# A change to a kernel

A Trainium2 kernel in raw Bass. Each change is traced through the code before it is run; then its result is given, and at the end why.

## The inputs

From the reference program:

~~~python
kernel_name = 'mk_gnn_resnorm_d4_gnn_r64_e3e996'
~~~

The reference program's inputs, by name, type and shape:

~~~text
x: float32 [100000, 16]
src: int32 [50000]
dst: int32 [50000]
edge_attr_16: float32 [50000, 16]
edge_type_8: int32 [50000]
L0_gnn_W_msg: float32 [16, 256]
L0_gnn_b_msg: float32 [256]
L0_gnn_W_attn: float32 [16, 256]
L0_gnn_b_attn: float32 [256]
L1_gnn_W_tp: float32 [16, 16, 16]
L1_gnn_weight: float32 [16, 16]
L1_gnn_bias: float32 [16]
L2_gnn_eps1: float32 []
L2_gnn_w1a: float32 [16, 16]
L2_gnn_b1a: float32 [16]
L2_gnn_w1b: float32 [16, 16]
L2_gnn_b1b: float32 [16]
L2_gnn_eps2: float32 []
L2_gnn_w2a: float32 [16, 16]
L2_gnn_b2a: float32 [16]
L2_gnn_w2b: float32 [16, 16]
L2_gnn_b2b: float32 [16]
L3_gnn_edge_emb: float32 [8, 256]
L3_gnn_w_ih: float32 [48, 16]
L3_gnn_w_hh: float32 [48, 16]
L3_gnn_b_ih: float32 [48]
L3_gnn_b_hh: float32 [48]
~~~

## The kernel

This version passes the check below. Parts that the changes do not touch are left out, as marked.

~~~python
from contextlib import ExitStack
import concourse.bass as bass
from concourse import mybir
FP32 = mybir.dt.float32
BF16 = mybir.dt.bfloat16
I32 = mybir.dt.int32
FP16 = mybir.dt.float16
ALU = mybir.AluOpType
ACT = mybir.ActivationFunctionType
AX = mybir.AxisListType.X
P = 128
F = 16
N_NODES = 100000
N_EDGES = 50000
TYPES = 8
SLOTS = 56
NODE_TILE = P * SLOTS
NODE_TILES = -(-N_NODES // NODE_TILE)
NP = NODE_TILES * NODE_TILE
PACK = P // F
PACKS = SLOTS // PACK
W = SLOTS * F
ET = 512
TILES = -(-N_EDGES // ET)
EP = TILES * ET
SUB = ET // P
# ... lines 27 to 34 left out
SG = 8
# ... lines 36 to 41 left out
LOOP_FROM, LOOP_TO, DEPTH = 6, TILES - 4, 5
# ... lines 43 to 56 left out
def build_program(nc, x, ef, wlog, repcon, src_t, dst_t, next_t, src_row, dst_row, prev_row, type_row, first_row,
                  const, par, par16, block_node, out):
    assert EP % G == 0 and GROUPS % 2 == 0 and TILES % 2 == 0 and NODE_TILES % 2 == 0
    ctx = ExitStack()
    with ctx:
        def sb(name, shape, dt=FP32):
            return ctx.enter_context(nc.sbuf_tensor(name, shape, dt))
# ... lines 64 to 120 left out
        xidx = sb("xidx", [P, 2 * SUB], I32)
        fidx = [sb(f"fidx{b}", [P, SUB], I32) for b in range(2)]
        xg = sb("xg", [P, 2 * SUB, F])
        xq = sb("xq", [P, 2 * SUB, PARTS, F])
# ... lines 125 to 128 left out
        hS, ww, lnd, inv = halves[0:4]
        e1, rat = halves[4:6], halves[6:8]
        LONG = CH * (ET + 1)
        longs = [arena[:, 8 * UNIT + k * LONG:8 * UNIT + (k + 1) * LONG] for k in range(9)]
        uu, dd, den, num = (longs[2 * k:2 * k + 2] for k in range(4))
        qq = longs[8]
        by_half = lambda t: t.rearrange("p (h e) -> p h e", h=CH)
        body = lambda t: by_half(t)[:, :, 1:ET + 1]
        lead = lambda t: by_half(t)[:, :, 0:1]
        final = lambda t: by_half(t)[:, :, ET:ET + 1]
        at_mx = (N_UNITS - 2) * UNIT
        mx = [arena[:, at_mx + b * (UNIT + 2):at_mx + (b + 1) * (UNIT + 2)].rearrange("p (h e) -> p h e", h=CH)
              for b in range(2)]
        fts = [sb(f"fts{b}", [P, SUB * F]) for b in range(2)]
        kcol = [sb(f"kcol{b}", [P, GJ], I32) for b in range(2)]
        kcf = [sb(f"kcf{b}", [P, GJ]) for b in range(2)]
        cnt = [sb(f"cnt{b}", [P, GJ]) for b in range(2)]
        kdf = sb("kdf", [P, GJ])
        kmd = sb("kmd", [P, GJ])
        sidx = [sb(f"sidx{b}", [P, GJ], I32) for b in range(2)]
        y_last = [sb(f"y_last{b}", [P, P]) for b in range(2)]
        cmb = [sb(f"cmb{b}", [P, GJ, F]) for b in range(2)]
        xin = [sb(f"xin{b}", [P, W]) for b in range(2)]
        ain = [sb(f"ain{b}", [P, W]) for b in range(2)]
        yout = [sb(f"yout{b}", [P, W]) for b in range(2)]
        vv = sb("vv", [P, W])
        xm = sb("xm", [P, W])
        st = sb("st", [P, 6, SLOTS])
        eps_col = sb("eps_col", [P, 1])
        wbk = [sb(f"wb{k}", [P, 4 * F * F]) for k in range(2)]
        bd = [sb(f"bd{k}", [P, P]) for k in range(4)]
        bdg = [sb(f"bdg{k}", [P, 4 * P]) for k in range(2)]
        bgate = sb("bgate", [P, 4, F])
        flat = lambda t: t.rearrange("p a b -> p (a b)")
        tile_of = lambda k: spare[k][:, 0:W]
        krow = [t[:, 0:G].bitcast(I32) for t in ain]
        eqm = [t[:, 0:G] for t in yout]
        y_sum = extra[:, 0:COLS * F]
        red = [extra[:, COLS * F + b * SG * F:COLS * F + (b + 1) * SG * F] for b in range(2)]
        turned_oneh, xblk = ([spare[2 * k + b] for b in range(2)] for k in range(2))
        masked = spare[4]
        rel_row = [spare[5 + b][:, 0:UNIT // 2].bitcast(BF16) for b in range(2)]
# ... lines 171 to 177 stand in the diff
        sq_first = extra[:, 7 * UNIT:7 * UNIT + W]
        rin = [edge_in[:, b * 2 * ET:b * 2 * ET + W] for b in range(2)]
        zz, yy, yT, hT, ex, zc = (tile_of(k) for k in range(3, 9))
        gate_set = [extra[:, 0:4 * UNIT], arena[:, (N_ACC + 1) * UNIT:(N_ACC + 5) * UNIT]]
        gates = [[t[:, a * UNIT:a * UNIT + W] for a in range(4)] for t in gate_set]
        rh, nn, zx = (tile_of(k) for k in (14, 11, 12))
        m_turned, x_turned = [tile_of(13), hT], [yT, rin[0]]
        sT = [spare[4][:, 0:P], spare[4][:, P:2 * P]]
        prod = [spare[5][:, 0:512], spare[5][:, 512:1024]]
        raw, pool_prod = ([spare[a][:, 0:512], spare[a][:, 512:1024], spare[8][:, 512 * k:512 * (k + 1)]]
                          for k, a in enumerate((6, 7)))
# ... lines 189 to 194 stand in the diff
        k_same, k_far, k_m, k_idx = (sem(n) for n in ("k_same", "k_far", "k_m", "k_idx"))
        tables_out, next_in = sem("tables_out"), sem("next_in")
        w_tp, w_made, w_bias = sem("w_tp"), sem("w_made"), sem("w_bias")
        main_in = pair("main_in")
        fidx_made, xidx_made, x_gathered = sem("fidx_made"), sem("xidx_made"), sem("x_gathered")
        xT_ps, xT_sb, h_ps, h_sb, wa_ps, wm_ps = (sem(n) for n in ("xT_ps", "xT_sb", "h_ps", "h_sb", "wa_ps", "wm_ps"))
        e2_done, m_first, m_done, e1_done, w_done, r_done, p_first, q_first = (
            sem(n) for n in ("e2_done", "m_first", "m_done", "e1_done", "w_done", "r_done", "p_first", "q_first"))
        p_done, c_done, q_done, den_done, num_done, ln_done, inv_done, rat_done = (
            sem(n) for n in ("p_done", "c_done", "q_done", "den_done", "num_done", "ln_done", "inv_done", "rat_done"))
        x_cast, split_done, casts = sem("x_cast"), sem("split_done"), sem("casts")
        ft_ps, ft_sb = sem("ft_ps"), sem("ft_sb")
        ft_scattered = pair("ft_scattered")
        sum_in, rel_in, added = pair("sum_in"), pair("rel_in"), [sem(f"added{k}") for k in range(TABLES)]
        y_zero, blk_done, turned_done, expand_ps, masked_done, red_done, y_done_all = (
            sem(n) for n in ("y_zero", "blk_done", "turned_done", "expand_ps", "masked_done", "red_done", "y_done_all"))
        first_in, row_made, counted, v_shift, v_ones, v_n, v_t, v_b, v_idx = (
            sem(n) for n in ("first_in", "row_made", "counted", "v_shift", "v_ones", "v_n", "v_t", "v_b", "v_idx"))
        v_rows, v_rel, v_cast, v_turned, v_off, slots_done, offs_in, src_in, type_in = (
            sem(n) for n in ("v_rows", "v_rel", "v_cast", "v_turned", "v_off", "slots_done", "offs_in",
                             "src_in", "type_in"))
        d_gathered = [sem(f"d_gathered{q}") for q in range(QUEUE)]
        picked, tiles_ready, io_done, mask_done, y_copied = (
            sem(n) for n in ("picked", "tiles_ready", "io_done", "mask_done", "y_copied"))
        oneh_done, placed_done, slot_ps, acc_done = (
            sem(n) for n in ("oneh_done", "placed_done", "slot_ps", "acc_done"))
        kcf_done, eq_done, kdf_done, kmd_done, sidx_done, comb_ps, comb_sb = (
            sem(n) for n in ("kcf_done", "eq_done", "kdf_done", "kmd_done", "sidx_done", "comb_ps", "comb_sb"))
        tmask_done, zt_done, ztT_ps, ztT_sb, ym_ps, msg_done = (
            sem(n) for n in ("tmask_done", "zt_done", "ztT_ps", "ztT_sb", "ym_ps", "msg_done"))
        ACC_ZEROS = 1
        POOL_FROM = TILE_GROUPS + 1
        TYPES_DONE = TILE_GROUPS + TILE_GROUPS % 2
        def slot_sums(k, n):
            if k < DST_PASSES - 1:
                return ps[0] if n % 2 else ps[2]
            return ps[0] if n > TYPES_DONE and n % 2 else ps[2]
        node_in, late_in, stored = pair("node_in"), pair("late_in"), pair("stored")
        v_done, s_own, s_xm, s_sq, s_ln, s_sd, y_done = (
            sem(n) for n in ("v_done", "s_own", "s_xm", "s_sq", "s_ln", "s_sd", "y_done"))
        b_tps, b_tsb, b_ps, b_pool, b_z, b_zb = (
            sem(n) for n in ("b_tps", "b_tsb", "b_ps", "b_pool", "b_z", "b_zb"))
# ... lines 237 to 239 left out
        l_max, l_zc, l_ex, l_se, l_ln, l_t = (sem(n) for n in ("l_max", "l_zc", "l_ex", "l_se", "l_ln", "l_t"))
        u_tps, u_tsb, u_ps, u_g, u_sig, u_rh, u_in, u_n, u_zx, u_zd = (
            sem(n) for n in ("u_tps", "u_tsb", "u_ps", "u_g", "u_sig", "u_rh", "u_in", "u_n", "u_zx", "u_zd"))
# ... lines 243 to 252 left out
        def tiles_for(n):
            return min(-(-SG * (n + 1) // PACKS), NODE_TILES)
# ... lines 255 to 270 left out
        NODE_HALF = NODE_TILES // 2
        def node_steps(eng, step, peeled=1):
            step(0, 0)
            step(0, 1)
            with eng.Fori(1, NODE_HALF - peeled) as i:
                step(i, 0)
                step(i, 1)
            for k in range(NODE_HALF - peeled, NODE_HALF):
                step(k, 0)
                step(k, 1)
        def softmax_steps(eng, step):
            steps(eng, step, 0, LOOP_FROM, LOOP_TO, TILES + DEPTH)
# ... lines 283 to 286 left out
        def rows(table, i, c):
            return table[ntile(2 * i + c), :].rearrange("(g p j) f -> p g (j f)", g=PACKS, p=P)
        def tiled(buf):
            return buf.rearrange("p (g q) -> p g q", g=PACKS)
# ... lines 291 to 307 left out
        node_loads = [[(xin, x), (ain, ft_t)], [(xin, sums[0]), (ain, sums[1]), (rin, sums[2])], [(xin, x2_t)],
                      [(xin, h_t)], [(ain, x3_t)]]
        late_loads = {3: (ain, x2_t), 4: (xin, x3_t)}
        node_store = [None, x2_t, h_t, x3_t, out]
        loads_before = [sum(len(n) for n in node_loads[:k]) * NODE_HALF for k in range(NODE_PHASES + 1)]
        def node_count(ph, i, c):
            return NODE_TILES * ph + 2 * i + c
# ... lines 315 to 318 left out
        def wait_late(eng, ph, i, c):
            eng.wait_ge(late_in[c], 16 * i + 16 * (NODE_HALF * (ph - 3) + 1))
        def wait_loaded(eng, ph, i, c):
            eng.wait_ge(node_in[c % 2], 16 * loads_before[ph] + 16 * len(node_loads[ph]) * (nth(i, c) + 1))
        @block.sync
        def _(sp):
            def wait(sem_, value):
                sp.wait_ge(sem_, value)
                if not static(value):
                    sp.nop(nofuse=True)
# ... lines 329 to 340 left out
            for q in range(SQ):
                sp.dma_start(growt[0:TILES, q * P:(q + 1) * P].bitcast(I32),
                             type_row.rearrange("(q t e) -> q t e", q=SQ, e=P)[q]).then_inc(type_in, 16)
            wait(zero_made, 2)
            wait(k_far, 1)
            sp.dma_start(far_row[0:EP].rearrange("(p c) -> p c", p=P), kt).then_inc(tables_out, 16)
            sp.dma_start(far_row[EP:EP + 1].rearrange("(a n) -> a n", a=1), zero[0:1, 0:1]).then_inc(tables_out, 16)
            wait(row_made, 1)
            sp.dma_start(slot_rows, sl_row[:, :]).then_inc(tables_out, 16)
            wait(tables_out, 48)
            sp.dma_start(offs[:, :], slot_rows.rearrange("(b a) p -> b (a p)", b=1)).then_inc(offs_in, 16)
            wait(v_cast, 4)
            sp.dma_start(rel_t.rearrange("(q p) e -> p q e", p=P), rel_b.rearrange("p (q e) -> p q e", q=SQ)
                         ).then_inc(tables_out, 16)
            def load_step(i, c):
                if inside(i, c, TILES):
                    b = c % 2
                    if later(i, c, 2):
                        wait(wm_ps, 2 * i + c - 1)
                        wait(m_done, 2 * i + c - 1)
# ... lines 361 to 363 left out
                if static(i):
                    for t in range(3 * c, min(3 * c + 3, NODE_TILES)):
                        sp.dma_start(rows(ft_t, 0, t), tiled(zero[:, :])).then_inc(ft_zero, 16)
                if not static(i) and c == 0:
                    for k in range(TABLES):
                        sp.dma_start(sums[k][bass.ds((i - LOOP_FROM // 2) * CLEAR_ROWS, CLEAR_ROWS), :]
                                     .rearrange("(p k) f -> p (k f)", p=P), zero[:, 0:CLEAR_SLOTS * F]
                                     ).then_inc(sums_zero, 16)
            softmax_steps(sp, load_step)
            def node_stage(ph):
                def load_one(i, c, buf, table, done):
                    sp.dma_start(tiled(buf[c][:, :]), rows(table, i, c)).then_inc(done[c], 16)
                def load(i, c):
                    for buf, table in node_loads[ph]:
                        load_one(i, c, buf, table, node_in)
                def load_late(i, c):
                    if ph in late_loads:
                        load_one(i, c, *late_loads[ph], late_in)
                def free(i, c):
                    if ph == 4:
                        wait(u_tps, 2 * i + c + 1)
                    else:
                        wait(g_y, NODE_TILES * (ph - 2) + 2 * i + c + 1)
                def step(i, c):
                    d = (c + 1) % 2
                    i1 = i + (c + 1) // 2
                    if ph >= 2 and inside(i, c + 3, NODE_TILES):
                        free(i1, d)
                        load(i1 + 1, d)
                    wait(y_done, node_count(ph, i, c) + 1)
                    if ph:
                        sp.dma_start(rows(node_store[ph], i, c), tiled(yout[c][:, :])).then_inc(stored[c], 16)
                    if inside(i, c + 2, NODE_TILES):
                        if ph < 2:
                            load(i + 1, c)
                        load_late(i + 1, c)
                for c in range(2):
                    load(0, c)
                    load_late(0, c)
                if ph >= 2:
                    sum_by_destination(ph - 2)
                    free(0, 0)
                    load(1, 0)
                node_steps(sp, step, peeled=2)
                for c in range(2):
# ... lines 409 to 418 stand in the diff
                        return
                    b = c % 2
                    if later(i, c, 2):
                        wait(sidx_done, 2 * i + c - 1)
                    cols = bass.ds((2 * i + c) * GJ, GJ)
                    sp.dma_start(kcol[b][:, :], key_t[:, cols]).then_inc(sum_in[b], 16)
                    sp.dma_start(krow[b], key_row[bass.ds((2 * i + c) * G, G)].rearrange("(a n) -> a n", a=1)
                                 .broadcast_to((P, G))).then_inc(sum_in[b], 16)
                def load_rel(i, c):
                    if not inside(i, c, SLOT_GROUPS):
                        return
                    if later(i, c, 2):
                        wait(turned_done, 2 * i + c - 1)
                    sp.dma_start(rel_row[c % 2], rel_t[bass.ds((2 * i + c) * SG, SG), :]
                                 .rearrange("(a s) e -> a (s e)", a=1).broadcast_to((P, SG * P))
                                 ).then_inc(rel_in[c % 2], 16)
# ... lines 435 to 444 stand in the diff
                    load_nodes(t + 2)
                    if t == 0:
                        load_rel(0, 2)
                        issued = 3
                    for n in first_tile_with(1, t):
                        load_rel(0, n + 3)
                        issued = n + 4
                    if t >= NODE_TILES - 2:
                        load_keys(0, t - NODE_TILES + 2)
                for n in range(issued, AHEAD + 2):
                    load_rel(0, n)
                expand_steps(sp, step)
            def sum_by_destination(k):
                for g in range(TILE_GROUPS):
# ... lines 459 to 466 stand in the diff
            node_stage(1)
            for k in range(DST_PASSES):
                node_stage(k + 2)
        @block.gpsimd
        def _(pool):
            pool.iota(kspare, pattern=[[P, COLS]], base=NP, channel_multiplier=1).then_inc(counted, 1)
            pool.iota(vcnt, pattern=[[1, COLS]], base=0, channel_multiplier=0).then_inc(counted, 1)
            pool.iota(sl_i[:, :], pattern=[[P, SQ]], base=0, channel_multiplier=1).then_inc(counted, 1)
            def row_gathers():
                pool.wait_ge(v_idx, 1)
                for q in range(SQ):
                    pool.indirect_dma_start(grow[:, q * P:(q + 1) * P].bitcast(I32), None,
                                            dst_row.rearrange("(t e) -> t e", e=P),
                                            bass.IndirectOffsetOnAxis(ap=sl_ti[:, q:q + 1], axis=0)
                                            ).then_inc(v_rows, 16)
            def step(i, c):
                if inside(i, c - 5, TILES):
                    b = (c - 5) % 2
                    if not later(i, c - 5, 1):
                        pool.wait_ge(ft_zero, 16 * NODE_TILES)
                    pool.wait_ge(ft_sb, 2 * i + c - 5 + 1)
                    pool.wait_ge(fidx_made, 2 * i + c - 5 + 1)
                    pool.nop(nofuse=True)
                    for k in range(SUB):
                        pool.indirect_dma_start(ft_t, bass.IndirectOffsetOnAxis(ap=fidx[b][:, k:k + 1], axis=0),
                                                fts[b][:, k * F:(k + 1) * F], None).then_inc(ft_scattered[b], 16)
                if c % 2:
                    gather(i, c + 3)
            def gather(i, c):
                if not inside(i, c, TILES):
                    return
                pool.wait_ge(xidx_made, nth(i, c) + 1)
                if later(i, c, 2):
                    pool.wait_ge(split_done, 2 * nth(i, c) - 1)
                pool.nop(nofuse=True)
                for k in range(2 * SUB):
                    pool.indirect_dma_start(xg[:, k, :], None, x,
                                            bass.IndirectOffsetOnAxis(ap=xidx[:, k:k + 1], axis=0)
                                            ).then_inc(x_gathered, 16)
            gather(0, 0)
            row_gathers()
            gather(0, 2)
# ... lines 509 to 511 left out
            def first_adds(n):
# ... lines 513 to 517 left out
                for j in range(SG):
                    if n or j:
                        pool.wait_ge(y_done_all, SG * n + j)
                    o = y_sum[:, bass.ds(at[j], F)]
                    pool.tensor_tensor(o, o, red[n % 2][:, j * F:(j + 1) * F], ALU.add).then_inc(y_done_all, 1)
            def sum_by_source():
                pool.wait_ge(picked, 2)
                pool.wait_ge(y_zero, 2)
                for n in range(AHEAD):
                    first_adds(n)
                pool.wait_ge(sums_zero, 16 * CLEARS * TABLES)
                sent = [0] * TABLES
                for n in range(GROUPS):
                    pool.wait_ge(comb_sb, n + 1)
                    pool.wait_ge(sidx_done, n + 1)
                    for j in range(GJ):
                        k = table_of(n, j)
                        if sent[k]:
                            pool.wait_ge(added[k], 16 * sent[k])
                        sent[k] += 1
                        pool.indirect_dma_start(sums[k],
                                                bass.IndirectOffsetOnAxis(ap=sidx[n % 2][:, j:j + 1], axis=0),
                                                cmb[n % 2][:, j, :], None, compute_op=ALU.add).then_inc(added[k], 16)
            def sum_by_destination(k, table):
                for b in range(2):
                    pool.wait_ge(stored[b], 16 * NODE_HALF * (k + 1))
                for g in range(TILE_GROUPS):
                    n = TILE_GROUPS * k + g
                    if n >= QUEUE:
                        pool.wait_ge(tiles_ready, n - QUEUE + 1)
                    for j in range(SG):
                        t = g * SG + j
                        pool.indirect_dma_start(dy[:, t, :], None, table,
                                                bass.IndirectOffsetOnAxis(ap=srci[:, t:t + 1], axis=0)
                                                ).then_inc(d_gathered[n % QUEUE], 16)
            def bilinear(i, c):
                for g in range(PACKS):
                    n = pack_count(i, c, g)
                    for k in range(1, 4):
                        pool.wait_ge(b_read[k], n + 1)
                        if has_packs_before(i, c, g):
                            pool.wait_ge(b_z, 4 * (n - 1) + k + 1)
                        multiply(pool, pool_prod[k - 1], raw[k - 1], x1_of(i, c), g, k).then_inc(b_pool, 1)
            sum_by_source()
# ... lines 562 to 567 stand in the diff
                b = n % 2
                pool.wait_ge(slot_ps, 2 * (last_pass + n - 1))
                pool.wait_ge(y_copied, last_pass + n + 1)
                pool.tensor_tensor(
                    placed[b].rearrange("p (s j f) -> p s j f", s=SG, f=F),
                    jmask[:, n * SG * PACK:(n + 1) * SG * PACK].rearrange("p (s j) -> p s j", s=SG)
                    .unsqueeze(3).broadcast_to((P, SG, PACK, F)),
                    y_last[b].rearrange("p (s f) -> p s f", s=SG).unsqueeze(2).broadcast_to((P, SG, PACK, F)),
                    ALU.mult).then_inc(placed_done, 1)
        @block.scalar
        def _(act):
            def step(i, c):
                b = c % 2
                n = 2 * i + c
                if inside(i, c, TILES):
                    if later(i, c, 1):
                        act.wait_ge(m_done, n)
                        act.activation(mx[b][:, :, 0:1], mx[1 - b][:, :, ET:ET + 1], ACT.Copy).then_inc(m_first, 1)
                    act.wait_ge(h_ps, n + 1)
                    if later(i, c, 1):
                        act.wait_ge(e1_done, n)
                    act.activation(flat(hS), ps[2][:, :], ACT.Copy).then_inc(h_sb, 1)
                if inside(i, c - 1, TILES) and later(i, c - 1, 1):
                    act.wait_ge(den_done, n - 1)
                    act.activation(lead(uu[1 - b]), final(den[b]), ACT.Copy).then_inc(p_first, 1)
                    act.wait_ge(num_done, n - 1)
                    act.activation(lead(qq), final(num[b]), ACT.Copy).then_inc(q_first, 1)
                if inside(i, c - 4, TILES):
                    act.wait_ge(ft_ps, 2 * i + c - 4 + 1)
                    if later(i, c - 4, 2):
                        act.wait_ge(ft_scattered[b], 16 * SUB * nth(i, c - 4))
                    act.activation(fts[b][:, :], ps[3][:, 512:512 + SUB * F], ACT.Copy).then_inc(ft_sb, 1)
                    act.activation(fidx[b][:, :], ko[:, bass.ds((2 * i + c - 4) * SUB, SUB)],
                                   ACT.Copy).then_inc(fidx_made, 1)
                if c % 2 == 0:
                    copy_xidx(i, c + 4)
                if inside(i, c - 2, TILES):
                    act.wait_ge(den_done, 2 * i + c - 2 + 1)
                    if later(i, c - 2, 1):
                        act.wait_ge(inv_done, 2 * i + c - 2)
                    act.activation(lnd[:, :, :], body(den[b]), ACT.Ln).then_inc(ln_done, 1)
                    act.wait_ge(ln_done, 2 * i + c - 2 + 1)
                    if later(i, c - 2, 1):
                        act.wait_ge(rat_done, 2 * i + c - 2)
                    act.activation(inv[:, :, :], lnd[:, :, :], ACT.Exp, scale=-1.0).then_inc(inv_done, 1)
                copy_xT(i, c + 1)
                if c % 2 == 0:
                    cast_x(i, c + 2)
                if inside(i, c, TILES):
                    act.wait_ge(w_done, n + 1)
                    if later(i, c, 2):
                        act.wait_ge(num_done, n - 1)
                    act.activation(body(uu[b]), ww[:, :, :], ACT.Relu, scale=-1.0).then_inc(r_done, 1)
                    act.activation(body(dd[b]), ww[:, :, :], ACT.Relu).then_inc(r_done, 1)
# ... lines 622 to 625 left out
            def cast_x(i, c):
                if not inside(i, c, TILES):
                    return
                act.wait_ge(x_gathered, 32 * SUB * (nth(i, c) + 1))
# ... lines 630 to 632 left out
            def copy_xidx(i, c):
                if not inside(i, c, TILES):
                    return
                if later(i, c, 2):
                    act.wait_ge(x_gathered, 32 * SUB * nth(i, c))
                act.activation(xidx[:, :], srci[:, bass.ds((2 * i + c) * SUB, 2 * SUB)], ACT.Copy).then_inc(xidx_made, 1)
            def copy_xT(i, c):
                if not inside(i, c, TILES):
# ... lines 641 to 653 left out
            def norm(ph, i, c, between=None):
                n = node_count(ph, i, c)
                act.wait_ge(s_xm, n + 1)
# ... lines 657 to 665 left out
            def sum_by_source():
# ... lines 667 to 698 left out
                for t in range(NODE_TILES):
# ... lines 700 to 706 left out
                act.wait_ge(y_done, NODE_TILES)
# ... lines 708 to 710 left out
            def sum_by_destination(k):
# ... lines 712 to 714 left out
                if k:
                    act.wait_ge(g_hsb, NODE_TILES * k)
                act.activation(io_p, io_8[:, :], ACT.Copy).then_inc(io_done, 1)
                act.wait_ge(y_done, node_count(k + 2, 0, 0))
                for t in range(NODE_TILES):
                    act.activation(acc[:, t * W:(t + 1) * W], zero[:, :], ACT.Copy)
                act.activation(acc[:, NODE_TILES * W:(BLOCKS + 1) * P], zero[:, 0:(BLOCKS + 1) * P - NODE_TILES * W],
# ... lines 722 to 770 left out
            def copy_turned(i, c, g):
                if not inside(i, c, NODE_TILES):
# ... lines 773 to 779 left out
            def bilinear_pack(i, c, g):
                if not inside(i, c, NODE_TILES):
# ... lines 782 to 797 left out
            node_steps(act, bilinear)
            sum_by_destination(0)
            def gin_turned(q, i, c):
                if not inside(i, c, NODE_TILES):
                    return
                act.wait_ge(g_tps, NODE_TILES * q + 2 * i + c + 1)
                act.activation(yT, ps[0][:, 0:W], ACT.Copy).then_inc(g_tsb, 1)
            def gin_hidden(q, i, c):
                if not inside(i, c, NODE_TILES):
                    return
                n = NODE_TILES * q + 2 * i + c
# ... lines 809 to 815 left out
            node_steps(act, gin)
# ... lines 817 to 828 left out
            node_steps(act, gin_out)
            sum_by_destination(2)
            def gru(i, c):
                n = 2 * i + c
                act.wait_ge(u_g, PACKS * (n + 1))
                act.activation(gates[c][0], gates[c][0], ACT.Sigmoid).then_inc(u_sig, 1)
                act.activation(gates[c][1], gates[c][1], ACT.Sigmoid).then_inc(u_sig, 1)
                act.wait_ge(u_in, n + 1)
                act.activation(nn, gates[c][2], ACT.Tanh).then_inc(u_n, 1)
                gru_turned(i, c + 2)
                norm(4 - 1, i, c)
            def gru_turned(i, c):
                if not inside(i, c, NODE_TILES):
# ... lines 842 to 850 left out
            node_steps(act, gru)
        @block.tensor
        def _(pe):
# ... lines 854 to 861 left out
            def turn_slots():
                pe.wait_ge(v_cast, 3)
                pe.wait_ge(row_made, 1)
                for q in range(SQ):
                    pe.transpose(ps[1][:, q * P:(q + 1) * P], relp_s[:, q * P:(q + 1) * P], ident)
                    pe.transpose(ps[1][:, 512 + q * P:512 + (q + 1) * P], relj_s[:, q * P:(q + 1) * P], ident)
                    last = pe.transpose(ps[3][:, 512 + q * TILES:512 + (q + 1) * TILES],
                                        type_s[0:TILES, q * P:(q + 1) * P], ident[0:TILES, 0:TILES])
                last.then_inc(v_turned, 1)
            def step(i, c):
                b = c % 2
                n = 2 * i + c
                if inside(i, c - 4, TILES):
# ... lines 875 to 877 left out
                    for k in range(SUB):
# ... lines 879 to 882 left out
                if inside(i, c, TILES):
# ... lines 884 to 891 left out
                    for k, used, made in ((0, w_done, wa_ps), (1, e1_done, wm_ps)):
                        if later(i, c, 1):
                            pe.wait_ge(used, n)
                        elif k == 0:
                            pe.wait_ge(w_made, TYPES)
# ... lines 897 to 904 left out
            def transpose(i, c):
                if not inside(i, c, TILES):
# ... lines 907 to 911 left out
                for k in range(SUB):
                    last = pe.matmul(ps[3][0:PARTS * F, k * P:(k + 1) * P],
                                     high(xq[:, c % 2 * SUB + k, :, :].rearrange("p a f -> p (a f)")), identb[:, :],
# ... lines 915 to 999 left out
            def turn(i, c, g):
                if not inside(i, c, NODE_TILES):
# ... lines 1002 to 1008 left out
                for table in (xin, ain, rin):
                    last = pe.matmul(ps[0][:, 512 * par_:512 * par_ + P], table[c % 2][:, g * P:(g + 1) * P], ident,
                                     start=table is xin, stop=table is rin)
# ... lines 1012 to 1027 left out
            node_steps(pe, bilinear)
            sum_by_destination(0)
            def gin(q, i, c):
                n = NODE_TILES * q + 2 * i + c
# ... lines 1032 to 1045 left out
            node_steps(pe, lambda i, c: gin(0, i, c))
            sum_by_destination(1)
            node_steps(pe, lambda i, c: gin(1, i, c))
            sum_by_destination(2)
            def turn_gates(n):
                if n >= NODE_TILES:
# ... lines 1052 to 1060 left out
            def gru(i, c):
                n = 2 * i + c
                turn_gates(n + 1)
                pe.wait_ge(u_tsb, 2 * (n + 1))
                for g in range(PACKS):
                    bank = ps[2 + g // 2 % 2][:, 512 * (g % 2):512 * (g % 2 + 1)]
                    if g >= 4:
                        pe.wait_ge(u_g, PACKS * n + g - 3)
                    elif later(i, c, 1):
                        pe.wait_ge(u_g, PACKS * n + min(g - 2, 0))
                    pe.matmul(bank, m_turned[c % 2][:, g * P:(g + 1) * P], bdg[0][:, :], start=True, stop=False)
                    pe.matmul(bank, x_turned[c % 2][:, g * P:(g + 1) * P], bdg[1][:, :], start=False, stop=True).then_inc(u_ps, 1)
            wait_sums(pe, 2)
            turn_gates(0)
            for n in range(NODE_TILES):
                gru(0, n)
        @block.vector
        def _(dve):
            def split(i, c):
                if not inside(i, c, TILES):
# ... lines 1081 to 1093 left out
            dve.tensor_scalar(kt, kd, -1.0, -FAR, ALU.add, ALU.mult).then_inc(k_far, 1)
# ... lines 1095 to 1099 left out
            dve.tensor_tensor(vsum, vrow, vcnt, ALU.add).then_inc(v_shift, 1)
# ... lines 1101 to 1106 left out
            dve.tensor_scalar(sl_t[:, :], sl_n[:, :], -1.0, 0.0, ALU.add, ALU.max).then_inc(v_t, 1)
# ... lines 1108 to 1118 left out
            dve.tensor_scalar(sl_tab[:, 2 * SQ:3 * SQ], sl_gi[:, :], 1.0, None, ALU.add).then_inc(v_off, 1)
# ... lines 1120 to 1125 left out
            dve.tensor_tensor(ko, kt2, kdst, ALU.add).then_inc(k_idx, 1)
# ... lines 1127 to 1131 left out
            dve.tensor_copy(type_s[0:TILES, :], growt[0:TILES, :].bitcast(I32)).then_inc(v_cast, 1)
# ... lines 1133 to 1154 left out
            dve.tensor_tensor(flatg[:, 0:32], prm[:, A_BIH:A_BIH + 32], prm[:, A_BHH:A_BHH + 32],
                              ALU.add).then_inc(w_bias, 1)
            dve.tensor_copy(flatg[:, 32:48], prm[:, A_BIH + 32:A_BIH + 48]).then_inc(w_bias, 1)
            dve.tensor_copy(flatg[:, 48:64], prm[:, A_BHH + 32:A_BHH + 48]).then_inc(w_bias, 1)
            dve.tensor_scalar(prm[:, A_EPS1:A_EPS1 + 2], prm[:, A_EPS1:A_EPS1 + 2], 1.0, None,
                              ALU.add).then_inc(w_bias, 1)
# ... lines 1161 to 1193 left out
            def step(i, c):
# ... lines 1195 to 1199 left out
                if inside(i, c, TILES):
# ... lines 1201 to 1207 left out
                    for h in range(CH):
                        last = dve.tensor_tensor_scan(mx[b][:, h, 1:ET + 1], ps[0][:, h * ET:(h + 1) * ET], far[b][:, :],
                                                      mx[b][:, h, 0:1], ALU.max, ALU.add)
# ... lines 1211 to 1214 left out
                    dve.tensor_tensor(ww[:, :, :], e2p, mx[b][:, :, 0:ET], ALU.subtract).then_inc(w_done, 1)
                    dve.wait_ge(wm_ps, n + 1)
                    dve.tensor_tensor(flat(e1[b]), ps[1][:, :], flat(hS), ALU.mult).then_inc(e1_done, 1)
                if inside(i, c - 1, TILES):
# ... lines 1219 to 1227 left out
                    dve.tensor_tensor_scan(den[o], dd[o], uu[o], 0.0, ALU.mult, ALU.add).then_inc(den_done, 1)
# ... lines 1229 to 1231 left out
                    dve.tensor_tensor_scan(num[o], dd[o], qq, 0.0, ALU.mult, ALU.add).then_inc(num_done, 1)
                if inside(i, c - 2, TILES):
# ... lines 1234 to 1249 left out
            def norm(ph, n_norm, i, c, v, between=()):
                n = NODE_TILES * n_norm + 2 * i + c
                dve.wait_ge(v_done, n + 1)
                dve.tensor_reduce(st[:, 0, :], slots(v), AX, ALU.add).then_inc(s_own, 1)
                dve.wait_ge(s_own, 2 * n + 1)
                dve.scalar_tensor_tensor(slots(xm[:, :]), over(st[:, 0, :]), -1.0 / F, slots(v),
                                         ALU.mult, ALU.add).then_inc(s_xm, 1)
# ... lines 1257 to 1259 left out
                dve.tensor_reduce(st[:, 1, :], slots(sq[:, :] if ph else sq_first), AX, ALU.add).then_inc(s_own, 1)
# ... lines 1261 to 1268 left out
            def sum_by_source():
# ... lines 1270 to 1291 left out
                def expand_sum(i, c):
# ... lines 1293 to 1297 left out
                    dve.tensor_reduce(red[b].rearrange("p (s f) -> p s f", s=SG),
                                      masked.rearrange("p (s f j) -> p s f j", s=SG, f=F), AX, ALU.add
                                      ).then_inc(red_done, 1)
                def expand(i, c):
# ... lines 1302 to 1314 left out
                    for j in range(SG):
                        dve.wait_ge(y_done_all, SG * n + j)
                        o = y_sum[:, bass.ds(at[j], F)]
                        dve.tensor_tensor(o, o, red[b][:, j * F:(j + 1) * F], ALU.add).then_inc(y_done_all, 1)
                def keys(i, c):
# ... lines 1320 to 1343 left out
                    dve.tensor_tensor(sidx[b][:, :], kmd[:, :], kcf[b][:, :], ALU.add).then_inc(sidx_done, 1)
# ... lines 1345 to 1351 left out
                for t in range(NODE_TILES):
                    wait_loaded(dve, 0, t // 2, t % 2)
                    dve.tensor_tensor(vv[:, :], xin[t % 2][:, :], ain[t % 2][:, :], ALU.add).then_inc(v_done, 1)
                    ready = first_tile_with(1, t)
                    if ready:
                        norm(0, 0, t // 2, t % 2, vv[:, :],
                             [lambda n=ready[0]: expand_mask(0, n), lambda n=ready[0]: expand_sum(0, n)])
                        expanded = ready[0] + 1
                    else:
                        norm(0, 0, t // 2, t % 2, vv[:, :])
# ... lines 1362 to 1365 left out
            def sum_by_destination(k):
                base = SLOT_GROUPS * k
                typed = k == DST_PASSES - 1
                iota = cst[:, C_IOTA:C_IOTA + TYPES].unsqueeze(1)
                by_slot = lambda t: t.rearrange("p (s q) -> p s q", s=SG)
                dve.wait_ge(io_done, k + 1)
                def place_types(g):
# ... lines 1373 to 1377 left out
                    dve.tensor_tensor(tmask[b][:, :, :], iota.broadcast_to((P, SG, TYPES)),
                                      typ[:, g * SG:(g + 1) * SG].unsqueeze(2).broadcast_to((P, SG, TYPES)),
# ... lines 1380 to 1382 left out
                    dve.tensor_tensor(zt[b].rearrange("p (t k f) -> p t k f", t=SG, f=F),
                                      tmask[b][:, :, :].unsqueeze(3).broadcast_to((P, SG, TYPES, F)),
                                      dy[:, g * SG:(g + 1) * SG, :].unsqueeze(2).broadcast_to((P, SG, TYPES, F)),
# ... lines 1386 to 1405 left out
                def collect(i, c):
# ... lines 1407 to 1410 left out
                    for j in range(SG):
# ... lines 1412 to 1415 left out
                        dve.tensor_tensor(o, o, slot_sums(k, c)[:, j * P:(j + 1) * P], ALU.add).then_inc(acc_done, 1)
# ... lines 1417 to 1436 left out
            dve.tensor_tensor(jmask.rearrange("p (s j) -> p s j", j=PACK),
                              cst[:, C_IOTA:C_IOTA + TYPES].unsqueeze(1).broadcast_to((P, slot_count, PACK)),
# ... lines 1439 to 1441 left out
            def first_pair(i, c, g):
                if not inside(i, c, NODE_TILES):
# ... lines 1444 to 1449 left out
            def bilinear_pack(i, c, g):
                if not inside(i, c, NODE_TILES):
# ... lines 1452 to 1454 left out
                for k in range(PACK // 2):
# ... lines 1456 to 1460 left out
                    dve.tensor_reduce(slots(zz)[:, s0:s0 + 2, :],
                                      ([prod[n_par(c, g)]] + pool_prod)[k].rearrange("p (s w u) -> p s w u", s=2, u=F),
                                      AX, ALU.add).then_inc(b_z, 1)
            def bilinear(i, c):
# ... lines 1465 to 1468 left out
                dve.tensor_tensor(slots(zz), slots(zz),
                                  prm[:, A_BTP:A_BTP + F].unsqueeze(1).broadcast_to((P, SLOTS, F)),
                                  ALU.add).then_inc(b_zb, 1)
                dve.wait_ge(b_zb, m + 1)
                dve.tensor_tensor(vv[:, :], zz, x1_of(i, c), ALU.add).then_inc(v_done, 1)
                norm(1, 1, i, c, vv[:, :], [lambda g=g: bilinear_pack(i, c + 1, g) for g in range(2)])
# ... lines 1475 to 1477 left out
            node_steps(dve, bilinear)
            sum_by_destination(0)
            def gin_ahead(q, ph, i, c):
                if not inside(i, c, NODE_TILES):
                    return
                n = NODE_TILES * q + 2 * i + c
# ... lines 1484 to 1486 left out
                dve.scalar_tensor_tensor(yy, xin[c % 2][:, :], prm[:, A_EPS1 + q:A_EPS1 + q + 1], acc_of(i, c),
                                         ALU.mult, ALU.add).then_inc(g_y, 1)
            def gin(q, ph, i, c, dst):
                n = NODE_TILES * q + 2 * i + c
# ... lines 1491 to 1493 left out
                dve.tensor_tensor(slots(dst), slots(ps[2][:, 0:W]),
                                  prm[:, a:a + F].unsqueeze(1).broadcast_to((P, SLOTS, F)),
                                  ALU.add).then_inc(g_o, 1)
                dve.wait_ge(g_o, n + 1)
            def gin_first(i, c):
                gin_ahead(0, 2, i, c + 1)
                gin(0, 2, i, c, zz)
                wait_yout(2, i, c)
                dve.tensor_scalar(yout[c][:, :], zz, 0.0, None, ALU.max).then_inc(y_done, 1)
            wait_sums(dve, 0)
            gin_ahead(0, 2, 0, 0)
            node_steps(dve, gin_first)
            sum_by_destination(1)
            def gin_second(i, c):
                gin(1, 3, i, c, zz)
                n = 2 * i + c
                dve.tensor_reduce(st[:, 4, :], slots(zz), AX, ALU.max).then_inc(l_max, 1)
                dve.wait_ge(l_max, n + 1)
                dve.tensor_tensor(slots(zc), slots(zz), over(st[:, 4, :]), ALU.subtract).then_inc(l_zc, 1)
                gin_ahead(1, 3, i, c + 1)
                dve.wait_ge(l_ex, n + 1)
                dve.tensor_reduce(st[:, 4, :], slots(ex), AX, ALU.add).then_inc(l_se, 1)
                dve.wait_ge(l_zc, n + 1)
                wait_late(dve, 3, i, c)
                dve.tensor_tensor(vv[:, :], zc, ain[c][:, :], ALU.add).then_inc(l_t, 1)
                dve.wait_ge(l_ln, n + 1)
                dve.wait_ge(l_t, n + 1)
                dve.tensor_tensor(slots(vv[:, :]), slots(vv[:, :]), over(st[:, 5, :]),
                                  ALU.subtract).then_inc(v_done, 1)
                norm(3, 2, i, c, vv[:, :])
            wait_sums(dve, 1)
            gin_ahead(1, 3, 0, 0)
            node_steps(dve, gin_second)
            sum_by_destination(2)
            def gru(i, c):
                n = 2 * i + c
                gates_ahead(i, c + 1, range(PACKS // 2 + 1))
                dve.wait_ge(u_sig, 2 * (n + 1))
                dve.wait_ge(u_g, PACKS * (n + 1))
                dve.tensor_tensor(rh, gates[c][0], gates[c][3], ALU.mult).then_inc(u_rh, 1)
                dve.wait_ge(u_rh, n + 1)
                dve.tensor_tensor(gates[c][2], rh, gates[c][2], ALU.add).then_inc(u_in, 1)
                gates_ahead(i, c + 1, range(PACKS // 2 + 1, PACKS))
                dve.wait_ge(u_n, n + 1)
                wait_late(dve, 4, i, c)
# ... lines 1539 to 1545 stand in the diff
                norm(4, 3, i, c, vv[:, :])
            def gates_ahead(i, c, packs):
                if not inside(i, c, NODE_TILES):
                    return
                n = 2 * i + c
                wait_loaded(dve, 4, i, c)
                for g in packs:
                    bank = ps[2 + g // 2 % 2][:, 512 * (g % 2):512 * (g % 2 + 1)].rearrange("p (a j f) -> p a j f", a=4, f=F)
                    gate_cols = gate_set[c % 2].rearrange("p (a k) -> p a k", a=4)[:, :, g * P:(g + 1) * P]
                    dve.wait_ge(u_ps, PACKS * n + g + 1)
                    dve.tensor_tensor(gate_cols.rearrange("p a (j f) -> p a j f", f=F), bank,
                                      bgate[:, :, :].unsqueeze(2).broadcast_to((P, 4, PACK, F)),
                                      ALU.add).then_inc(u_g, 1)
            gates_ahead(0, 0, range(PACKS))
            node_steps(dve, gru)
def kernel(**inputs):
    import numpy as np
    import concourse.bacc as bacc
    from concourse.bass_utils import run_bass_kernel_spmd
    a = {k: np.asarray(v) for k, v in inputs.items()}
    def padded(v, n, fill):
        return np.concatenate([v, np.full((n - len(v),) + v.shape[1:], fill, v.dtype)])
    def edge_tiles(v):
        return np.ascontiguousarray(v.reshape(COLS, P).T)
    tiled = lambda w: np.tile(w, (PACK, 1))
    on_all = lambda v: np.tile(v.reshape(1, -1), (P, 1))
    src, dst = padded(a["src"], EP, N_NODES), padded(a["dst"], EP, N_NODES)
    none = np.full((1,), NP, dst.dtype)
    p = np.arange(P)
    const = np.zeros((P, C_N), np.float32)
    const[:, C_ID:C_ID + P] = np.eye(P)
    const[:, C_TRI:C_TRI + G] = np.arange(G)[None] - (G - P) <= p[:, None]
    const[:, C_BLK:C_BLK + PACK] = p[:, None] // F == np.arange(PACK)[None]
    const[:, C_TRASH:C_TRASH + GJ] = NP + np.arange(GJ)[None] * P + p[:, None]
    const[:, C_IOTA:C_IOTA + TYPES] = np.arange(TYPES)[None]
    const[:, C_SELO:C_SELO + F] = p[:, None] % F == np.arange(F)[None]
    block_node = np.tile((PACK * p[None, :] + np.arange(PACK, dtype=np.float32)[:, None]).reshape(1, -1), (P, 1))
    rep = np.zeros((F, CH, P), np.float32)
    for h in range(CH):
        rep[PACK * h + p // F, h, p] = 1.0
    par = np.concatenate([
        on_all(a["L1_gnn_bias"]), on_all(a["L2_gnn_b1b"]), on_all(a["L2_gnn_b2b"]),
        on_all(a["L3_gnn_b_ih"]), on_all(a["L3_gnn_b_hh"]),
# ... lines 1589 to 1592 left out
        a["L3_gnn_edge_emb"].reshape(TYPES, F, F).transpose(0, 2, 1).reshape(P, F),
# ... lines 1594 to 1616 left out
~~~

## The check

Each version is built for the chip and then run in the instruction-level simulator with its race detector on. The run must end, and the outputs must be finite and agree with the reference within bounds. A version can fail by a data race, a semaphore race, a deadlock, NaN or inf, wrong values, a read of memory that it has not written, or a refusal by the build. The simulator fills memory that was never written with NaN and refuses most reads of bytes that still belong to an earlier tile.

## Change 1, to the kernel above

~~~diff
--- before.py
+++ after.py
@@ -171,7 +171,6 @@
         dy = extra[:, 0:COLS * F].rearrange("p (t f) -> p t f", f=F)
         jmask = sb("jmask", [P, SLOT_GROUPS * SG * PACK], BF16)
         io_8 = sb("io_8", [P, P])
-        tmask = [sb(f"tmask{b}", [P, SG, TYPES]) for b in range(2)]
         oneh, placed, zt = ([spare[2 * k + b] for b in range(2)] for k in range(3))
         ztT = [spare[6], extra[:, COLS * F:COLS * F + UNIT]]
         sq = tile_of(0)
@@ -189,6 +188,8 @@
         ps = [ctx.enter_context(nc.psum_tensor(f"ps{k}", [P, 1024], FP32)) for k in range(4)]
         ysl = [ps[3][:, 512 * b:512 * b + P] for b in range(2)]
         msg, io_p = ps[1][:, 0:P], ps[1][:, 512:512 + P]
+        at_mask = [512 + P + b * SG * TYPES for b in range(2)]
+        tmask = [ps[1][:, a:a + SG * TYPES].rearrange("p (s k) -> p s k", s=SG) for a in at_mask]
         block = ctx.enter_context(nc.Block())
         cst_in, keys_in, zero_made, first_made = (sem(n) for n in ("cst_in", "keys_in", "zero_made", "first_made"))
         ft_zero, sums_zero = sem("ft_zero"), sem("sums_zero")
@@ -409,10 +410,10 @@
                     if ph:
                         wait(stored[c], 16 * NODE_HALF * ph)
             def first_norm_and_sum_by_source(key_t, key_row):
-                def load_nodes(t):
+                def load_nodes(t, loads=node_loads[0]):
                     if t >= NODE_TILES:
                         return
-                    for buf, table in node_loads[0]:
+                    for buf, table in loads:
                         sp.dma_start(tiled(buf[t % 2][:, :]), rows(table, 0, t)).then_inc(node_in[t % 2], 16)
                 def load_keys(i, c):
                     if not inside(i, c, GROUPS):
@@ -435,10 +436,15 @@
                 def step(i, c):
                     load_rel(i, c + AHEAD + 2)
                     load_keys(i, c + 2)
-                load_nodes(0)
-                load_nodes(1)
+                wait(w_done, TILES)
                 load_rel(0, 0)
                 load_rel(0, 1)
+                load_nodes(0, node_loads[0][:1])
+                load_nodes(1, node_loads[0][:1])
+                for b in range(2):
+                    wait(ft_scattered[b], 16 * SUB * TILES // 2)
+                load_nodes(0, node_loads[0][1:])
+                load_nodes(1, node_loads[0][1:])
                 issued = 2
                 for t in range(NODE_TILES):
                     wait(y_done, t + 1)
@@ -459,8 +465,6 @@
                     n = TILE_GROUPS * k + g
                     wait(d_gathered[n % QUEUE], 16 * SG * (n // QUEUE + 1))
                     sp.nop(nofuse=True).then_inc(tiles_ready, 1)
-            for b in range(2):
-                wait(ft_scattered[b], 16 * SUB * TILES // 2)
             first_norm_and_sum_by_source(src_t, src_row)
             for k in range(TABLES):
                 wait(added[k], 16 * landed(k, 0, GROUPS))
@@ -562,6 +566,13 @@
             node_steps(pool, bilinear)
             for k, table in enumerate((x2_t, h_t, x3_t)):
                 sum_by_destination(k, table)
+            def gru(i, c):
+                n = 2 * i + c
+                pool.wait_ge(u_n, n + 1)
+                wait_late(pool, 4, i, c)
+                pool.wait_ge(s_xm, NODE_TILES * 3 + n)
+                pool.tensor_tensor(vv[:, :], nn, xin[c][:, :], ALU.add).then_inc(l_t, 1)
+            node_steps(pool, gru)
             last_pass = SLOT_GROUPS * (DST_PASSES - 1)
             pool.wait_ge(placed_done, last_pass + POOL_FROM)
             for n in range(POOL_FROM, SLOT_GROUPS):
@@ -1539,7 +1550,6 @@
                 dve.tensor_tensor(zx, xin[c][:, :], nn, ALU.subtract).then_inc(u_zx, 1)
                 dve.wait_ge(u_zx, n + 1)
                 dve.tensor_tensor(rh, zx, gates[c][1], ALU.mult).then_inc(u_zd, 1)
-                dve.tensor_tensor(vv[:, :], nn, xin[c][:, :], ALU.add).then_inc(l_t, 1)
                 dve.wait_ge(u_zd, n + 1)
                 dve.wait_ge(l_t, NODE_TILES + n + 1)
                 dve.tensor_tensor(vv[:, :], vv[:, :], rh, ALU.add).then_inc(v_done, 1)
~~~

### Trace

1. The hunks, in order.
 - `tmask` leaves SBUF (`sb(f"tmask{b}", ...)` removed).
 - `tmask` becomes two views of `ps[1]` at columns 512 + 128 + b·64, that is 640..703 and 704..767, behind `io_p` (512..639).
 - `load_nodes` gains a `loads` argument.
 - The sync prologue of the source sums waits `w_done` at TILES, loads `rel_row` for groups 0 and 1, loads `xin` for tiles 0 and 1, then waits `ft_scattered`, then loads `ain`.
 - The old `ft_scattered` wait before `first_norm_and_sum_by_source` goes.
 - GpSimd gains `gru`, run by `node_steps(pool, gru)`, which writes `vv` and increments `l_t`. It stands after the three `sum_by_destination` calls and before the `last_pass` loop.
 - VectorE loses the same add of `nn` and `xin[c]` into `vv`.

2. Constants. NODE_TILE = 128·56 = 7168, so NODE_TILES = 14 and NODE_HALF = 7. TILES = ceil(50000/512) = 98, EP = 50176, and the edge columns are 392. With SG = 8 the tile groups number 392/8 = 49, so POOL_FROM = 50. The definitions of TILE_GROUPS and SLOT_GROUPS are left out. However, `slot_sums` has a branch for `n > TYPES_DONE` (50), and GpSimd's `range(POOL_FROM, SLOT_GROUPS)` is the slot work past the typed groups. Slots must cover the 392 edge columns plus extra ones for node blocks, so this range is taken as non-empty.

3. `tmask` in PSUM. Is it legal? The writer is `dve.tensor_tensor(tmask[b][:, :, :], iota..., typ...)`. The tile is fp32, so each write is a 4-byte one, which the Trainium skill's PSUM page allows from VectorE. The next instruction takes `tmask` and `dy` as inputs. `dy` lies in `extra`, in SBUF, so there is one PSUM tensor input, and that page allows at most one. Columns 640..767 stay inside the second bank of `ps[1]` (512..1023). Both uses are on VectorE and GpSimd does not touch it. The operand form closes.

4. Can another engine meet VectorE in that bank? ScalarE writes `io_p` there with `act.activation(io_p, io_8[:, :], ACT.Copy).then_inc(io_done, 1)`, and VectorE begins with `dve.wait_ge(io_done, k + 1)`. `msg` is `ps[1][:, 0:P]`, the other bank. The VectorE and TensorE lines inside the typed pass are partly left out, so nothing further can be read. The printed pair is ordered.

5. Node loads. For tile 0, `node_in[0]` receives 16 from `xin` and later 16 from `ain`; tile 1 does the same on `node_in[1]`. `wait_loaded(dve, 0, 0, 0)` waits for 16·2·1 = 32, which needs both loads in full. Tile 2 is issued only after `wait(y_done, 1)`, so no other increment can stand in for them. `ain` reads `ft_t`, and it now follows `ft_scattered[b]` ≥ 16·4·98/2 = 3136 on each b, exactly the total of 49 tiles times 64. `xin` reads the input `x` and has its own SBUF tensor. These close.

6. `rel_row` is `spare[5]` and `spare[6]`, loaded now after `w_done` = 98 instead of after the last scatters. After the last `w_done`, VectorE still runs `e1`, the scans into `den` and `num`, and ScalarE the Ln and Exp of tiles 96 and 97. Does `spare[5]` lie over one of those units? The line that defines `spare` is left out, so whether this is a race cannot be decided. It stays a possible fault. The source `rel_t` was stored with `tables_out`; any wait for that store is not among the printed lines of this region, and the change leaves it after the 98 tiles.

7. GpSimd `gru`: operands. `nn` is `tile_of(11)`, `xin` and `vv` are SBUF, so GpSimd may read and write them. `u_n` ≥ n+1 says ScalarE has written `nn`. `wait_late` says the tile of `x3_t` is in `xin[c]`. `s_xm` ≥ 42 + n says the earlier norms have read `vv` for their subtraction: norm 4 uses n_norm = 3, so before tile n there are 42 + n increments. `l_t` has 14 from `gin_second`, and VectorE waits `NODE_TILES + n + 1` = 15 for n = 0. Counts agree.

8. Where does GpSimd reach that `gru`? Its queue reads, in order: `sum_by_destination(k, table)` for k = 0, 1, 2; `node_steps(pool, gru)`; then `pool.wait_ge(placed_done, last_pass + POOL_FROM)` and the loop that writes `placed[b]` for n = 50 up to SLOT_GROUPS − 1. Does the first `gru` step need anything from that later loop?

9. Follow it back. Tile 0 blocks at `pool.wait_ge(u_n, 1)`. `u_n` is incremented only by ScalarE's `act.activation(nn, gates[c][2], ACT.Tanh)`, after `act.wait_ge(u_in, 1)`. `u_in` comes from VectorE's `gru`, which stands after VectorE's `sum_by_destination(2)` and after `gates_ahead(0, 0, ...)`. That waits `u_ps`, which TensorE raises in `gru` behind `wait_sums(pe, 2)` and `turn_gates(0)`.

10. `last_pass = SLOT_GROUPS * (DST_PASSES - 1)` is the offset of pass 2, the very pass that `wait_sums(pe, 2)` closes. In that pass the slot products for n ≥ 50 need `placed[b]`, written from `y_last[b]` and `jmask` by GpSimd with `.then_inc(placed_done, 1)`. VectorE's `collect` adds `slot_sums(k, c)` into `o` with `acc_done`, and the branch `n > TYPES_DONE` shows that these late groups are collected in this pass. TensorE's own waiting lines are left out, but it cannot form the last slot sums without `placed`.

11. Could something else produce those `placed` tiles? VectorE may place groups below 50 in this pass, since GpSimd waits `placed_done` ≥ last_pass + 50 before it starts. Counts beyond that are GpSimd's own, one per n. They are behind the blocked `u_n` wait on the same engine. ScalarE's/VectorE's/GpSimd's queues are strict FIFO by the Trainium skill's PSUM page, so the later loop does not overtake the wait.

12. The cycle is therefore: GpSimd waits `u_n` = 1; `u_n` needs `u_in`; `u_in` needs the sums of pass 2; those sums need `placed` groups from 50 on; and these come only after GpSimd's `gru` loop. No schedule breaks it. The removed VectorE add is not the trouble, since the earlier placement of that add had nothing of the pass behind it.

13. Weighing. Legal PSUM use and the load counts close. The early `rel_row` load is a possible race that hidden lines decide, and it would be met earlier if real. The hang at GpSimd's first `u_n` wait is certain on every schedule as long as `range(POOL_FROM, SLOT_GROUPS)` has at least one trip. The forecast is that the run stops without ending in the third destination pass.

Verdict before the run: it deadlocks (chance of passing: 4 in 100).

### Result

The version deadlocked.

~~~text
DeadlockException: Deadlock detected!
simulate(): machine quiescent with 6 timeline(s) still parked — deadlock:
  Core 0: PL waits for ACT, ACT waits for PL.
  The program has branches, so an instruction said to be still to come may never run.
  Core 0: PL is stuck at I-8414 (EventSemaphore, just before kernel.py:574): u_n (Sem250) is 0 and must be >= 1. ACT I-15890 (Activation, kernel.py:848) would add 1, but comes 185 instructions after I-30613, where ACT is stuck; 5 more instructions would add to it.
  Core 0: ACT is stuck at I-30613 (FusedRegOps, just before kernel.py:766): placed_done (Sem191) is 174 and must be >= 175. PL I-8460 (TensorTensor, kernel.py:582) would add 1, but comes 21 instructions after I-8414, where PL is stuck; 11 more instructions would add to it.
  Core 0: SP is stuck at I-929 (DMACopy, kernel.py:376): u_tps (Sem243) is 0 and must be >= 1. PE I-20553 (Matmult, kernel.py:1070) would add 1, but comes 122 instructions after I-20395, where PE is stuck; 13 more instructions would add to it.
  Core 0: PE is stuck at I-20395 (EventSemaphore, just before kernel.py:997): placed_done (Sem191) is 174 and must be >= 175. PL I-8460 (TensorTensor, kernel.py:582) would add 1, but comes 21 instructions after I-8414, where PL is stuck; 11 more instructions would add to it.
  Core 0: DVE is stuck at I-28577 (TensorTensor, kernel.py:1403): slot_ps (Sem192) is 348 and must be >= 350. PE I-20399 (Matmult, kernel.py:997) would add 1, but comes 4 instructions after I-20395, where PE is stuck; 23 more instructions would add to it.
~~~

## Trying a fix

The message names this cycle: GpSimd's `u_n` stays 0, needing ScalarE, while ScalarE needs `placed_done` 175 against 174, from GpSimd's `placed` loop behind that wait. The loop must run before `node_steps(pool, gru)`; moving that call alone keeps the add on GpSimd.

~~~diff
--- before.py
+++ after.py
@@ -573,5 +573,4 @@
                 pool.wait_ge(s_xm, NODE_TILES * 3 + n)
                 pool.tensor_tensor(vv[:, :], nn, xin[c][:, :], ALU.add).then_inc(l_t, 1)
-            node_steps(pool, gru)
             last_pass = SLOT_GROUPS * (DST_PASSES - 1)
             pool.wait_ge(placed_done, last_pass + POOL_FROM)
@@ -586,4 +585,5 @@
                     y_last[b].rearrange("p (s f) -> p s f", s=SG).unsqueeze(2).broadcast_to((P, SG, PACK, F)),
                     ALU.mult).then_inc(placed_done, 1)
+            node_steps(pool, gru)
         @block.scalar
         def _(act):
~~~

The late `placed` groups need nothing from `gru`, so the third pass can finish. The `l_t` wait orders each later Tanh, `s_xm` increment and load after the GpSimd add, and the counts agree. The first run had already passed the early loads and the typed groups. The remaining risk is a hidden reader of `vv` or an overlap with `nn` in the final stage, which never ran; it weighs little. Chance of passing: 87 in 100.

The patched version passed the check.

The run bears out that the loop's 12 increments need nothing from `gru`; the patched version was not run on a chip. The patch cures the fault and gives up no part of the change: the add stays on GpSimd. The forecast's claim that the typed groups had passed, and its small weight for a hidden reader of `vv`, rested partly on left-out lines. No other printed place needs mending.

## Why change 1 failed

The rule is the code's wait order together with the Trainium skill's PSUM page, which gives the GpSimdE queue as strict FIFO: an instruction behind a parked wait cannot release it. Before the change GpSimd had no wait on `u_n`, and the add stood in VectorE's `gru`, behind its own third pass. A chip would hang too: the semaphore dependencies cannot be satisfied.

The trace in hindsight. Steps 8 to 12 decided it. POOL_FROM = 50 and a non-empty loop, taken in step 2 with TILE_GROUPS and SLOT_GROUPS left out, are borne out: 174 − 50 = 124, which over two passes gives SLOT_GROUPS = 62 and 12 trips. Step 10 inferred TensorE's need for `placed` from left-out lines; the message confirms it. The message also shows a shorter cycle than step 12's: ScalarE is itself parked on `placed_done` ahead of its Tanh, so it does not reach its wait on `u_in`.

Step 6's possible `rel_row` race concerns lines that the patched version keeps, and it passed the check's race detector; that says nothing of the chip. Step 4's bank question, which rested partly on left-out lines, stands likewise.

To carry over. When work that waits on a later phase is added to an in-order engine queue, check whether instructions behind it in that queue still feed the phase that must finish first.
